# Moving the row-factor and finishing steps of the first adjacency product one block later

A Trainium2 kernel in raw Bass, reviewed for correctness before it was run.

## The reference

~~~python
import numpy as np
import jax
import jax.numpy as jnp
def _softmax(x, axis=-1):
    return jax.nn.softmax(x, axis=axis)
def _gelu(x):
    return jax.nn.gelu(x, approximate=True)
def _silu(x):
    return jax.nn.silu(x)
def _sigmoid(x):
    return jax.nn.sigmoid(x)
def _layernorm(x, axis=-1, eps=1e-05):
    m = jnp.mean(x, axis=axis, keepdims=True)
    v = jnp.var(x, axis=axis, keepdims=True)
    return (x - m) / jnp.sqrt(v + eps)
def _scatter_add(tgt, idx, src, axis=0):
    return tgt.at[idx].add(src)
def _segment_sum(src, seg, n):
    return jax.ops.segment_sum(src, seg, n)
kernel_name = 'mk_adj_resnorm_d2_adj_r2_e434e1'
def setup_inputs(seed: int=0):
    np.random.seed(seed)
    _w = jnp.asarray
    def _rec_inputs():
        import jax
        import jax.numpy as jnp
        _gk = jax.random.key(seed)
        x = -0.0004776 + 1.001 * jax.random.normal(jax.random.fold_in(_gk, 1), (2048, 512), jnp.float32)
        _a = jax.random.bernoulli(jax.random.fold_in(_gk, 2), 0.00390625, (2048, 2048))
        _a = jnp.logical_or(_a, jnp.eye(2048, dtype=bool))
        _af = _a.astype(jnp.float32)
        adj = _af
        return (x, adj)
    x, adj = _rec_inputs()
    def _L0_gnn_setup():
        import jax, jax.numpy as jnp
        import numpy as np
        N, H, E, HEADS = (1500, 512, 10000, 8)
        DK = H // HEADS
        key = jax.random.key(seed)
        k1, k2, k3, k4 = jax.random.split(key, 4)
        inst_feature = jax.random.normal(k1, (N, H), dtype=jnp.float32)
        rel_pair_index = jax.random.randint(k2, (E, 2), 0, N, dtype=jnp.int64)
        agg = jnp.zeros((N, N), dtype=jnp.float32)
        agg = agg.at[rel_pair_index[:, 0], rel_pair_index[:, 1]].set(1.0)
        agg = agg.at[jnp.arange(N), jnp.arange(N)].set(1.0)
        std = float(np.sqrt(2.0 / (H + DK)))
        Wq = jax.random.normal(k3, (H, H), dtype=jnp.float32) * std
        Wk = jax.random.normal(k4, (H, H), dtype=jnp.float32) * std
        bq = jnp.zeros((H,), dtype=jnp.float32)
        bk = jnp.zeros((H,), dtype=jnp.float32)
        return {'inst_feature': inst_feature, 'aggregator_matrix': agg, 'rel_pair_index': rel_pair_index, 'Wq': Wq, 'bq': bq, 'Wk': Wk, 'bk': bk}
    _L0_gnn_all = _L0_gnn_setup()
    _L0_gnn_in = {k: v for k, v in _L0_gnn_all.items() if k in ('rel_pair_index', 'Wq', 'bq', 'Wk', 'bk')}
    del _L0_gnn_all
    def _L1_gnn_setup():
        import jax, jax.numpy as jnp
        import numpy as np
        N = 4096
        D = 512
        def adjacent_mat(adj):
            adj = adj + jnp.eye(adj.shape[0], dtype=adj.dtype)
            deg = jnp.sum(adj, axis=1)
            dinv = jnp.where(deg > 0, deg ** (-0.5), 0.0).astype(adj.dtype)
            return dinv[:, None] * adj * dinv[None, :]
        key = jax.random.key(seed)
        k1, k2 = jax.random.split(key)
        x = jax.random.normal(k1, (N, D), dtype=jnp.float32)
        Coefficient2 = 1e-08 * jnp.ones((N, N), dtype=jnp.float32)
        A = jax.random.uniform(k2, (N, N), dtype=jnp.float32)
        return {'x': x, 'Coefficient2': Coefficient2, 'A': A}
    _L1_gnn_all = _L1_gnn_setup()
    _L1_gnn_in = {k: v for k, v in _L1_gnn_all.items() if k in ()}
    del _L1_gnn_all
    return {'x': x, 'adj': adj, 'L0_gnn_rel_pair_index': _L0_gnn_in['rel_pair_index'], 'L0_gnn_Wq': _L0_gnn_in['Wq'], 'L0_gnn_bq': _L0_gnn_in['bq'], 'L0_gnn_Wk': _L0_gnn_in['Wk'], 'L0_gnn_bk': _L0_gnn_in['bk']}
def reference(x, adj, L0_gnn_rel_pair_index, L0_gnn_Wq, L0_gnn_bq, L0_gnn_Wk, L0_gnn_bk):
    import jax
    import jax.numpy as jnp
    def _L0_gnn_ref(inst_feature, aggregator_matrix, rel_pair_index, Wq, bq, Wk, bk):
        import jax, jax.numpy as jnp
        import numpy as np
        N, H, E, HEADS = (1500, 512, 10000, 8)
        DK = H // HEADS
        n = inst_feature.shape[0]
        sub = rel_pair_index[:, 0]
        obj = rel_pair_index[:, 1]
        q = (inst_feature[sub] @ Wq.T + bq).reshape(-1, HEADS, DK)
        k = (inst_feature[obj] @ Wk.T + bk).reshape(-1, HEADS, DK)
        att = ((q * k).sum(-1) / np.sqrt(DK)).T.astype(inst_feature.dtype)
        scores = jnp.zeros((HEADS, n, n), dtype=inst_feature.dtype)
        scores = scores.at[:, sub, obj].set(att)
        mask = (1.0 - aggregator_matrix).astype(bool)
        scores = jnp.where(mask[None], -jnp.inf, scores)
        di = jnp.arange(n)
        scores = scores.at[:, di, di].set(1e-07)
        attn = jax.nn.softmax(scores, axis=2)
        aggregator_factor = attn.sum(axis=0) / HEADS
        return aggregator_factor @ inst_feature
    def _L1_gnn_ref(x, Coefficient2, A):
        import jax, jax.numpy as jnp
        import numpy as np
        N = 4096
        D = 512
        def adjacent_mat(adj):
            adj = adj + jnp.eye(adj.shape[0], dtype=adj.dtype)
            deg = jnp.sum(adj, axis=1)
            dinv = jnp.where(deg > 0, deg ** (-0.5), 0.0).astype(adj.dtype)
            return dinv[:, None] * adj * dinv[None, :]
        A_c = jax.lax.stop_gradient(A)
        adj = adjacent_mat((A_c + A_c.T) * 0.5)
        y = Coefficient2 @ adj
        y = y @ x
        return y
    x = _layernorm(x + _L0_gnn_ref(x, adj, L0_gnn_rel_pair_index, L0_gnn_Wq, L0_gnn_bq, L0_gnn_Wk, L0_gnn_bk), axis=-1)
    x = _layernorm(x + _L1_gnn_ref(x, adj, adj), axis=-1)
    return x
_drawn_inputs = setup_inputs
def setup_inputs(seed=0):
    import zlib
    import numpy as np
    out = dict(_drawn_inputs(seed))
    spreads = {'L0_gnn_bq': (0.0, 2.0), 'L0_gnn_bk': (0.0, 2.0)}
    factors = {'L0_gnn_Wq': 17.029, 'L0_gnn_Wk': 18.457}
    for name, (base, spread) in spreads.items():
        noise = np.random.default_rng([zlib.crc32(name.encode()), seed]).standard_normal(out[name].shape)
        drawn = base * np.exp(spread * noise) if base else spread * noise
        out[name] = jnp.asarray(drawn.astype(out[name].dtype))
    for name, factor in factors.items():
        out[name] = (out[name] * factor).astype(out[name].dtype)
    return out
~~~

## The kernel before

This version passed the check below.

Parts that the change does not touch are left out, as marked.

~~~python
import concourse.bass as bass
from concourse import mybir
from contextlib import ExitStack
def gnn_resnorm_kernel(nc: bass.Bass, x: bass.AP, adj: bass.AP, pairs: bass.AP, wq: bass.AP, bq: bass.AP,
                       wk: bass.AP, bk: bass.AP, out: bass.AP):
    f32, f16, i32 = mybir.dt.float32, mybir.dt.float16, mybir.dt.int32
    u8, u16 = mybir.dt.uint8, mybir.dt.uint16
    ALU, ACT, AX = mybir.AluOpType, mybir.ActivationFunctionType, mybir.AxisListType
    SIZE = {f32: 4, f16: 2, i32: 4, u8: 1}
    N, D = x.shape
    E = pairs.shape[0]
    P, HEADS, DK = 128, 8, 64
    NB, KB = N // P, D // P
    EC = 80
    EP = E // EC
    HI, LO = P, N // P
    G4, G8 = EC // 4, EC // 8
    NV = HEADS + 1
    SS = 2.0 ** 9
    MAGIC = 1.5 * 2.0 ** 23
    XS, WS, VS, ZS, AS = 2.0 ** 4, 2.0 ** 6, 2.0 ** 10, 2.0 ** 5, 2.0 ** 14
    EPS, DIAG = 1e-5, 1e-7
    LASTCOL = EC - 1
    COLUMN_GROUPS = [(0, 1), (1, 8)] + [(c, c + 8) for c in range(8, EC, 8)]
    FEW = 8
    K = 1024
    LOG_N, LOG_P, LOG_LO = 11, 7, 4
    assert EP * EC == E and EP <= P and HEADS * DK == D and HI * LO == N
    assert (1 << LOG_N, 1 << LOG_P, 1 << LOG_LO) == (N, P, LO)
    deg_tab = nc.dram_tensor("deg_tab", (N,), f32).ap()
    piece_tab = nc.dram_tensor("piece_tab", (2 * EP, 10), f32).ap()
    ctx = ExitStack()
    with ctx:
        ARENA = 212800
        arena = ctx.enter_context(nc.sbuf_tensor("arena", [P, ARENA], u8))
        ps = ctx.enter_context(nc.psum_tensor("ps", [P, 8, 512], f32))
        def place(first, shape, dt, end=None):
            n = SIZE[dt]
            for s in shape[1:]:
                n *= s
            assert first % 4 == 0 and first + n <= (end or ARENA), (first, n)
            v = arena[0:shape[0], first:first + n].bitcast(dt)
            names = "abcde"[:len(shape) - 1]
            if len(shape) > 2:
                v = v.rearrange(f"p ({' '.join(names)}) -> p {' '.join(names)}",
                                **{c: s for c, s in zip(names[1:], shape[2:])})
            return v
        def row_of(first, end):
            here = [first]
            def take(shape, dt=f32):
                v = place(here[0], shape, dt, end)
                n = SIZE[dt]
                for s in shape[1:]:
                    n *= s
                here[0] += (n + 3) // 4 * 4
                return v
            return take
        def packed(v, *dims):
            names = "abcdef"[:len(v.shape) - 1]
            n = 1
            for m in dims:
                n *= m
            flat = v.rearrange(f"p {' '.join(names)} -> p ({' '.join(names)})")[:, 0:n]
            names = "abcdef"[:len(dims)]
            return flat.rearrange(f"p ({' '.join(names)}) -> p {' '.join(names)}",
                                  **{a: m for a, m in zip(names[1:], dims[1:])})
        def sem(name):
            return ctx.enter_context(nc.semaphore(name))
        sym8 = place(0, [P, NB, N], u8)
        bias_in = place(32 * K, [P, 2, D], f32)
        bias_hi, bias_mid = place(36 * K, [P, 2, D], f16), place(38 * K, [P, 2, D], f16)
        adjT8 = place(32 * K, [P, NB, N], u8)
        xf = place(64 * K, [P, NB, D], f32)
        t_ = row_of(64 * K, 92 * K)
        cnt, incl = t_([P, LO, EC]), t_([P, LO, EC])
        tab = t_([P, EC, 3, LO], f16)
        picked = t_([EP, 2, 8 * 3 * LO])
        posf = t_([EP, EC, 3])
        restart = t_([P, LO, EC], f16)
        hotlo = t_([EP, EC, LO], f16)
        rank, junk = t_([EP, EC]), t_([P, P], f16)
        payhot = place(64 * K, [EP, EC, 2, EC], f16)
        acc = place(64 * K, [P, NB, D], f32)
        vhl = place(64 * K, [P, NB, 2, D], f16)
        e_ = row_of(80 * K, 112 * K)
        att = e_([EP, HEADS, EC])
        flagF, flagB = e_([EP, NV, EC], f16), e_([EP, NV, EC], f16)
        val, scF, scB = e_([EP, NV, EC]), e_([EP, NV, EC]), e_([EP, NV, EC])
        arg = e_([EP, 3, HEADS, EC])
        obj, weight = (e_([EP, EC]) for _ in range(2))
        selF, selL, tmpE = (e_([EP, EC]) for _ in range(3))
        subI = e_([EP, EC], i32)
        firstE = e_([EP, EC])
        row_parts, row_vals = e_([EP, EC, 5], f16), e_([EP, 2, EC])
        sums = e_([EP, 3, EC])
        x_first = e_([EP, D])
        piece, totals = e_([EP, 2, 10]), e_([EP, 2, NV])
        before16, before = e_([EP, 2, 4], f16), e_([EP, 2])
        x1 = place(96 * K, [P, NB, D], f32)
        wT = place(112 * K, [P, 2, KB, 2, D], f16)
        adj_in = place(96 * K, [P, 2, N], f32)
        deghot = place(92 * K, [EP, EC, EC], f16)
        xhl = place(128 * K, [P, NB, 2, D], f16)
        hot = place(160 * K, [EP, EC, HI], f16)
        tgt = place(160 * K, [EP, EC, EP], f16)
        rec = place(160 * K, [EP, 2 * EP, 10], f32)
        recprod = place(170 * K, [EP, NV, 2 * EP], f32)
        edge_x = place(160 * K, [EP, 2, 2, D], f32)
        edge_xT = place(168 * K, [P, 2, KB, 2, EP], f16)
        query = place(172 * K, [EP, D], f32)
        onehot = [place(b, [EP, NB, P], f16) for b in (160 * K, 166 * K)]
        y_ = [place(b, [EP, 2, D], f16) for b in (164 * K, 170 * K)]
        x_more = place(172 * K, [EP, D], f32)
        res = place(174 * K, [P, 2, D], f32)
        w_in = place(180 * K, [P, 2, KB, D], f32)
        hotT = place(180 * K, [P, EC, EP], f16)
        b_ = row_of(180 * K, 180 * K + 20000)
        prod = b_([EP, 2, D])
        b_([P, 4, D])
        stages = [place(b, [P, 2, NB, P], f16) for b in (184 * K, 166 * K)]
        staged16 = [stages[n // 2][:, n % 2] for n in range(4)]
        eqs = b_([EP, 2, 2 * EP])
        shift = b_([EP, EP + 1], f16)[:, 0:EP]
        same_row, sums16, ends = b_([EP, 2, 2, EP], f16), b_([EP, 2, 2, NV], f16), b_([EP, 2, NV])
        x_slots = [place(b, [P, 2, D], f32) for b in (180 * K, 192 * K)]
        xt = [x_slots[n // 2][:, n % 2] for n in range(4)]
        k_ = row_of(180 * K + 20000, ARENA)
        raw = k_([EP, EC, 2], i32)
        q32 = raw.rearrange("p c f -> p (c f)").bitcast(f32)
        tcol, tpart = q32[:, 0:EC], q32[:, EC:2 * EC]
        adj_idx, valid = k_([EP, EC], i32), k_([EP, EC])
        key, key16 = k_([EP, EC]), k_([EP, EC], f16)
        payload = k_([EP, 3, EC])
        corrE, sub, objI = valid, adj_idx.bitcast(f32), key.bitcast(i32)
        off, tot = k_([P, LO]), k_([P, LO])
        rowsum, adjii, degm, dinv, diag1, vscale, zscale, base = (k_([P, NB]) for _ in range(8))
        degr = k_([P, LO])
        row_got = k_([P, NB, 5])
        stat, mean_var = k_([P, 2, 8]), k_([P, 2, 2])
        neg_blocks, sub_in_block = k_([P, NB]), k_([EP, NB])
        rowtot, spread = k_([P, 1]), k_([P, 2])
        ones, width, perwidth, widthI = k_([P, 1]), k_([P, 1]), k_([P, 1]), k_([P, 1], i32)
        aoff, placed = spread[:, 0:1], spread[:, 1:2]
        ident32, upper = k_([P, P]), k_([P, P])
        ident16, iota = k_([P, P], f16), k_([P, P], f16)
        lower, const16 = k_([EP, EP + 1], f16), k_([P, P], f16)
        zeros = k_([P, LO])
        bias16 = k_([P, 2, D], f16)
        s_const = sem("constants")
        s_raw, s_w, s_b = sem("pairs_loaded"), sem("w_loaded"), sem("bias_loaded")
        s_x = [sem(f"x_loaded{n}") for n in range(4)]
        s_width, s_symadd, s_symsum, s_symdiag = sem("width"), sem("sym_added"), sem("sym_summed"), sem("sym_diagonal")
        s_attz = sem("attention_cleared")
        s_bias, s_idx, s_valid = sem("bias_split"), sem("adj_index"), sem("adj_picked")
        s_dve = sem("dve_chain")
        s_hot, s_group, s_hotT, s_rank = sem("hot_built"), sem("key_group"), sem("hotT_copied"), sem("ranked")
        s_cnt, s_rowtot, s_aoff = sem("counts_copied"), sem("row_totals"), sem("row_offsets")
        s_tab, s_pick, s_pickmul, s_picked = sem("table"), sem("pick_product"), sem("pick_mul"), sem("picked")
        s_columns, s_objhot, s_tgt = sem("column_one_hots"), sem("obj_one_hots"), sem("target_one_hots")
        s_degreehot = sem("degree_one_hots")
        s_onehots, s_perm, s_permcopied = sem("payload_one_hots"), sem("permuted"), sem("permuted_copied")
        s_tr, s_trhi, s_trlo = sem("transposed"), sem("transposed_hi"), sem("transposed_lo")
        s_adj = [sem(f"adj_loaded{n}") for n in range(2)]
        s_adjrow, s_fill, s_drain = sem("adj_rows_kept"), sem("stream_filled"), sem("stream_drained")
        s_degm, s_degst, s_degr = sem("degrees"), sem("degrees_stored"), sem("degrees_by_row")
        s_eidx, s_before16, s_before = sem("edge_indices"), sem("last_edges"), sem("edge_before")
        s_edgex = [sem(f"edge_x_gathered{n}") for n in range(2)]
        s_prod, s_att = sem("products"), sem("attention")
        s_edgeT, s_edgehi, s_edgelo = sem("edge_x_transposed"), sem("edge_x_hi"), sem("edge_x_lo")
        s_projected, s_query = sem("queries_and_keys"), sem("query_copied")
        s_xhi, s_xlo = sem("x_hi"), sem("x_lo")
        s_piece, s_pst = sem("pieces"), sem("pieces_stored")
        s_ends, s_sumparts, s_totals = sem("end_rows"), sem("end_sums"), sem("end_totals")
        s_rec = sem("pieces_spread")
        s_args, s_exp = sem("exponents"), sem("exponentials")
        s_st0, s_st1, s_mm1, s_acc = sem("adj_staged_by_scalar"), sem("adj_staged_by_pool"), sem("adj_x_product"), sem("adj_x_kept")
        s_xfirst, s_xmore = sem("x_rows_first_column"), sem("x_rows_more_columns")
        s_rel, s_onehot, s_parts = sem("sub_in_block"), sem("row_one_hot"), sem("row_parts")
        s_rowmm, s_rowadd = sem("row_values"), sem("row_values_added")
        s_base, s_x1init, s_more = sem("row_factors"), sem("x_in_x1"), sem("more_columns_added")
        s_morerel, s_moreoh, s_morehi, s_morey = (sem("more_sub_in_block"), sem("more_one_hot"), sem("more_rows_hi"),
                                                  sem("more_rows"))
        s_moremm, s_moreadd = sem("more_product"), sem("more_added")
        s_y0hi, s_y0, s_mmc = sem("corrected_rows_hi"), sem("corrected_rows"), sem("correction_product")
        s_xt = [sem(f"x_tile{n}") for n in range(4)]
        s_accx, s_res1, s_ln1 = sem("acc_with_x"), sem("residual1"), sem("ln1_chain")
        s_x1, s_vhi, s_vlo = sem("x1"), sem("v_hi"), sem("v_lo")
        s_st2, s_mm2, s_zhi, s_zlo = sem("sym_staged"), sem("sym_product"), sem("z_hi"), sem("z_lo")
        s_st3, s_mm3, s_ln3, s_y = sem("adj_staged"), sem("adj_product"), sem("ln3_chain"), sem("y")
        s_inv1, s_inv3 = sem("inverse_deviation1"), sem("inverse_deviation3")
        s_out = [sem(f"out_stored{n}") for n in range(2)]
        s_pool, s_res3 = sem("pool_chain"), sem("residual3")
        s_deg, s_degroot, s_vscale = sem("symmetric_degrees"), sem("degree_roots"), sem("v_scale")
        s_var1, s_root1, s_var3, s_root3 = sem("variance1"), sem("deviation1"), sem("variance3"), sem("deviation3")
        FIELDS = (2, 3)
        ps_hotT = [ps[:, n, :].bitcast(f16).rearrange("p (u e) -> p u e", u=8) for n in (1, 2)]
        ps_cnt = ps[:, 5:8, :].rearrange("p b c -> p (b c)")
        TRANSPOSES = 2 * KB
        CHUNKS = 4
        def chunks(W):
            size = EC // CHUNKS
            return [(k, first, min(first + size, W)) for k, first in enumerate(range(0, W, size))]
        QUARTERS = 4 * NB
        EXP_AT, TOTALS_AT, FACTORS_AT, FINISH_FROM = 3, 4, 5, 7
        SUMS_AT = {0: (0, 3), 1: (3, 6), 2: (6, 9), 3: (9, 11), 4: (11, 14), 5: (14, NB)}
        X1_AT = {FACTORS_AT: (0, 6), FACTORS_AT + 1: (6, NB)}
        CORR_BANKS, SYM_BANKS, ADJ_BANKS = (0, 1, 4, 5), (6, 7, 2, 3), (0, 1, 4, 5)
        FINISH_AT = {n: [] for n in range(NB)}
        for b in range(NB):
            FINISH_AT[max(FINISH_FROM + b // 2, b)].append(b)
        x_rows = x.rearrange("(b p) d -> p b d", p=P)
        adj_rows = adj.rearrange("(b p) j -> b p j", p=P)
        xb_rows = x.rearrange("(b p) d -> b p d", p=P)
        out_rows = out.rearrange("(b p) d -> b p d", p=P)
        block = ctx.enter_context(nc.Block())
        @block.sync
        def _(sp):
            def load_adj(b):
                sp.dma_start(adj_in[:, b % 2], adj_rows[b]).then_inc(s_adj[b % 2], 16)
            sp.dma_start(raw, pairs.rearrange("(p c) f -> p c f", p=EP)).then_inc(s_raw, 16)
            sp.dma_start(bias_in[:, 0], bk.partition_broadcast(P)).then_inc(s_b, 16)
            sp.dma_start(bias_in[:, 1], bq.partition_broadcast(P)).then_inc(s_b, 16)
            sp.dma_start(w_in[:, 0], wk.rearrange("(b p) d -> p b d", p=P)).then_inc(s_w, 16)
            sp.dma_start(w_in[:, 1], wq.rearrange("(b p) d -> p b d", p=P)).then_inc(s_w, 16)
            load_adj(0)
            load_adj(1)
            for b in range(0, NB, 4):
                sp.dma_start(xf[:, b:b + 4], x_rows[:, b:b + 4]).then_inc(s_x[b // 4], 16)
            for b in range(2, NB):
                sp.wait_ge(s_fill, 4 * (b - 1))
                sp.wait_ge(s_adjrow, b - 1)
                load_adj(b)
            sp.wait_ge(s_degm, 1)
            with nc.allow_non_contiguous_dma("2048 single values"):
                sp.dma_start(deg_tab.rearrange("(b p) -> p b", p=P), degm).then_inc(s_degst, 16)
            sp.wait_ge(s_degst, 16)
            sp.dma_start(degr, deg_tab.rearrange("(a b) -> a b", b=LO)).then_inc(s_degr, 16)
            sp.wait_ge(s_piece, 1)
            sp.dma_start(piece_tab.rearrange("(p k) v -> p k v", k=2), piece).then_inc(s_pst, 16)
            sp.wait_ge(s_pst, 16)
            sp.dma_start(rec.rearrange("p q v -> p (q v)"),
                         piece_tab.rearrange("q v -> (q v)").partition_broadcast(EP)).then_inc(s_rec, 16)
            for b in range(NB):
                if b == 2:
                    sp.wait_ge(s_parts, 1)
                if b >= 4:
                    sp.wait_ge(s_x1init, b - 3)
                sp.dma_start(xt[b % 4], xb_rows[b]).then_inc(s_xt[b % 4], 16)
            for n in range(2):
                sp.wait_ge(s_out[n], 16 * (NB // 2))
        @block.gpsimd
        def _(pool):
            chain = [0]
            def link(ins):
                chain[0] += 1
                ins.then_inc(s_pool, 1)
                pool.wait_ge(s_pool, chain[0])
            link(nc.gpsimd.memset(zeros, 0.0))
            link(nc.gpsimd.iota(neg_blocks, pattern=[[-P, NB]], base=0, channel_multiplier=0,
                                allow_small_or_imprecise_dtypes=True))
            link(nc.gpsimd.memset(ident32, 0.0))
            link(nc.gpsimd.affine_select(out=ident32, in_=ident32, compare_op=ALU.not_equal, fill=1.0, base=0,
                                         pattern=[[-1, P]], channel_multiplier=1))
            link(nc.gpsimd.tensor_copy(ident16, ident32))
            link(nc.gpsimd.iota(iota, pattern=[[1, P]], base=0, channel_multiplier=0,
                                allow_small_or_imprecise_dtypes=True))
            link(nc.gpsimd.memset(lower, 1.0))
            link(nc.gpsimd.affine_select(out=lower, in_=lower, compare_op=ALU.is_gt, fill=0.0, base=0,
                                         pattern=[[-1, EP + 1]], channel_multiplier=1))
            link(nc.gpsimd.memset(upper, 1.0))
            link(nc.gpsimd.affine_select(out=upper, in_=upper, compare_op=ALU.is_gt, fill=0.0, base=0,
                                         pattern=[[1, P]], channel_multiplier=-1))
            link(nc.gpsimd.memset(const16, XS * WS))
            link(nc.gpsimd.memset(ones, 1.0))
            nc.gpsimd.memset(bias16, 0.0).then_inc(s_const, 1)
            pool.wait_ge(s_idx, 1)
            adj_flat = adj.rearrange("i (j o) -> (i j) o", o=1)
            for c in range(EC):
                pool.indirect_dma_start(valid[:, c:c + 1], None, adj_flat,
                                        bass.IndirectOffsetOnAxis(ap=adj_idx[:, c:c + 1], axis=0)).then_inc(s_valid, 16)
            def times_obj(n, W):
                hots = packed(payhot, W, 2, W)
                for k, a, z in chunks(W):
                    pool.wait_ge(s_columns, CHUNKS * n + k + 1)
                    nc.gpsimd.tensor_tensor(hots[:, a:z, 1], hots[:, a:z, 0],
                                            payload[:, 1, a:z].unsqueeze(2).to_broadcast([EP, z - a, W]),
                                            ALU.mult).then_inc(s_objhot, 1)
            times_obj(0, EC)
            pool.wait_ge(s_width, 1)
            filled = pool.value_load(widthI[0:1, 0:1], min_val=1, max_val=EC)
            with pool.If(filled > FEW):
                times_obj(1, EC)
            with pool.Else():
                times_obj(1, FEW)
            pool.wait_ge(s_eidx, 1)
            def gather(first, end):
                for c in range(first, end):
                    if c >= 2:
                        pool.wait_ge(s_edgeT, 2 * c - 2)
                    for w, at in ((0, objI), (1, subI)):
                        pool.indirect_dma_start(edge_x[:, c % 2, w], None, x,
                                                bass.IndirectOffsetOnAxis(ap=at[:, c:c + 1], axis=0)).then_inc(s_edgex[c % 2], 16)
            gather(*COLUMN_GROUPS[0])
            pool.indirect_dma_start(x_first, None, x,
                                    bass.IndirectOffsetOnAxis(ap=objI[:, 0:1], axis=0)).then_inc(s_xfirst, 16)
            for first, end in COLUMN_GROUPS[1:]:
                with pool.If(filled > first):
                    gather(first, end)
            def stage(b, s):
                nc.gpsimd.tensor_copy(staged16[s], adjT8[:, :, bass.ds(b * P, P)]).then_inc(s_st1, 1)
            def stage_even(first, end):
                with pool.Fori(first, end - 1, 2) as b0:
                    pool.wait_ge(s_mm1, b0 - 1)
                    stage(b0, 0)
            stage(1, 1)
            stage_even(2, FINISH_FROM + 3)
            pool.wait_ge(s_base, 1)
            for first, end in COLUMN_GROUPS[1:]:
                with pool.If(filled > first):
                    for c in range(first, end):
                        if c > 1:
                            pool.wait_ge(s_morey, c - 1)
                        pool.indirect_dma_start(x_more, None, x,
                                                bass.IndirectOffsetOnAxis(ap=objI[:, c:c + 1], axis=0)).then_inc(s_xmore, 16)
            stage_even(FINISH_FROM + 3, NB)
            with pool.Fori(0, NB - 1, 2) as b0:
                for s in range(2):
                    pool.wait_ge(s_y, b0 + s + 1)
                    pool.dma_start(out_rows[b0 + s], xt[s]).then_inc(s_out[s], 16)
        @block.tensor
        def _(pe):
            def sort_groups(n, W):
                if n:
                    pe.wait_ge(s_permcopied, n)
                    pe.wait_ge(s_hotT, G4 * n)
                for g in range(W // 4):
                    for k, a, _z in chunks(W):
                        if a == 4 * g:
                            pe.wait_ge(s_hot, CHUNKS * n + k + 1)
                    if g >= 2:
                        pe.wait_ge(s_hotT, G4 * n + g - 1)
                    if g >= 2:
                        pe.wait_ge(s_rank, G4 * n + g - 1)
                    for u in range(4):
                        c = 4 * g + u
                        nc.tensor.transpose(ps_hotT[g % 2][:, u, 0:EP], hot[:, c], ident16[0:EP, 0:EP])
                        nc.tensor.matmul(ps_cnt[:, c * LO:(c + 1) * LO], hot[:, c], hotlo[:, c], start=True, stop=True)
                        r = nc.tensor.matmul(ps[0:EP, 3 + g % 2, u * P:u * P + EP],
                                             key16[:, c:c + 1].to_broadcast([EP, EP]), ident16[0:EP, 0:EP],
                                             start=True, stop=True)
                    r.then_inc(s_group, 1)
            def sort_offsets(n):
                pe.wait_ge(s_rowtot, n + 1)
                nc.tensor.matmul(ps[:, 3, 0:1], upper, rowtot, start=True, stop=True)
                nc.tensor.matmul(ps[:, 3, 1:2], rowtot.to_broadcast([P, P]), ones, start=True, stop=True).then_inc(s_aoff, 1)
            def sort_pick(n, W, fields):
                pe.wait_ge(s_tab, n + 1)
                pe.wait_ge(s_hotT, G4 * n + W // 4)
                for g in range(W // 8):
                    if g >= 2:
                        pe.wait_ge(s_pickmul, G8 * n + g - 1)
                    for u in range(8):
                        c = 8 * g + u
                        r = nc.tensor.matmul(ps[0:EP, 3 + g % 2, u * fields * LO:(u + 1) * fields * LO], hotT[:, c],
                                             tab[:, c, 0:fields].rearrange("p f b -> p (f b)"), start=True, stop=True)
                    r.then_inc(s_pick, 1)
            def sort_permute(n, W, fields):
                hots, degree = packed(payhot, W, 2, W), packed(deghot, W, W)
                for c in range(W):
                    for k, a, _z in chunks(W):
                        if a == c:
                            pe.wait_ge(s_tgt, CHUNKS * n + k + 1)
                            pe.wait_ge(s_onehots, CHUNKS * n + k + 1)
                    r = nc.tensor.matmul(ps[0:EP, 5, 0:2 * W], tgt[:, c], hots[:, c].rearrange("p f c -> p (f c)"),
                                         start=c == 0, stop=c == W - 1)
                    if fields == 3:
                        r = nc.tensor.matmul(ps[0:EP, 6, 0:W], tgt[:, c], degree[:, c],
                                             start=c == 0, stop=c == W - 1)
                r.then_inc(s_perm, 1)
            def sort(n, W):
                sort_groups(n, W)
                sort_offsets(n)
                sort_pick(n, W, FIELDS[n])
                sort_permute(n, W, FIELDS[n])
            pe.wait_ge(s_const, 1)
            pe.wait_ge(s_w, 32)
            for g in range(TRANSPOSES):
                for u in range(4):
                    r = nc.tensor.transpose(ps[:, g % 8, u * P:(u + 1) * P],
                                            w_in[:, g // KB, u, (g % KB) * P:(g % KB + 1) * P], ident32)
                r.then_inc(s_tr, 1)
            pe.wait_ge(s_bias, 1)
            pe.wait_ge(s_trhi, TRANSPOSES)
            pe.wait_ge(s_trlo, TRANSPOSES)
            for i in range(QUARTERS):
                b, q = divmod(i, 4)
                if q == 0:
                    pe.wait_ge(s_adj[b % 2], 16 * (b // 2 + 1))
                if i >= 4:
                    pe.wait_ge(s_drain, i - 3)
                for u in range(4):
                    j = 4 * q + u
                    r = nc.tensor.transpose(ps[:, q, u * P:(u + 1) * P], adj_in[:, b % 2, j * P:(j + 1) * P], ident32)
                r.then_inc(s_fill, 1)
# ... lines 405 to 467 left out
            for n in range(NB):
# ... lines 469 to 482 left out
                if n == 0:
                    for first, end in COLUMN_GROUPS[1:]:
                        with pe.If(columns > first):
                            project(first, end)
                if n == TOTALS_AT:
                    end_totals()
                if n == FACTORS_AT:
                    pe.wait_ge(s_parts, 1)
                    row_values(0)
                    for first, end in COLUMN_GROUPS[1:]:
                        with pe.If(columns > first):
                            for c in range(first, end):
                                row_values(c)
                if n == FINISH_FROM - 1:
                    for first, end in COLUMN_GROUPS[1:]:
                        with pe.If(columns > first):
                            for c in range(first, end):
                                more_corrections(c)
                if n == FINISH_FROM:
                    pe.wait_ge(s_more, 1)
                    pe.wait_ge(s_y0, 1)
# ... lines 504 to 509 left out
            EARLY = NB - 4
# ... lines 511 to 543 left out
        def _(act):
# ... lines 545 to 608 left out
            for n in range(NB):
# ... lines 610 to 612 left out
                if n in SUMS_AT:
                    act.wait_ge(s_symadd, 1)
                    sum_rows(*SUMS_AT[n])
                if n == EXP_AT:
                    act.wait_ge(s_args, 1)
                    with act.If(columns > FEW):
# ... lines 619 to 622 left out
                if n in X1_AT:
                    act.wait_ge(s_base, 1)
                    start_x1(*X1_AT[n])
                if n == FACTORS_AT:
                    act.wait_ge(s_deg, 1)
                    nc.scalar.activation(dinv, dinv, ACT.Sqrt).then_inc(s_degroot, 1)
                if n == FINISH_FROM:
                    act.wait_ge(s_vscale, 1)
                if n == NB - 2:
# ... lines 632 to 662 left out
        def _(dve):
            V = nc.vector
# ... lines 665 to 901 left out
            def softmax(W):
# ... lines 903 to 920 left out
                def row_maxima():
                    scan_both(HEADS, ALU.max)
                    T = fwd[:, 0:HEADS]
# ... lines 924 to 1097 left out
_INS = ['x', 'adj', 'L0_gnn_rel_pair_index', 'L0_gnn_Wq', 'L0_gnn_bq', 'L0_gnn_Wk', 'L0_gnn_bk']
_OUTS = [((2048, 512), 'float32')]
def kernel(**inputs):
# ... lines 1101 to 1106 left out
    for name in _INS:
        a = _np.ascontiguousarray(inputs[name])
        arrays[f"in_{name}_dram"] = a
        args.append(nc.dram_tensor(f"in_{name}_dram", a.shape, _mybir.dt.from_np(a.dtype), kind="ExternalInput").ap())
    for i, (shape, dtype) in enumerate(_OUTS):
        dt = _mybir.dt.from_np(_np.dtype(dtype))
        args.append(nc.dram_tensor(f"out_{i}_dram", shape, dt, kind="ExternalOutput").ap())
# ... lines 1114 to 1117 left out
~~~

## The change

The first product, adj times x, runs over 16 row blocks, and the softmax row factors and corrections are slotted between its blocks. The change moves the row-factor step from block 5 to block 6 and the start of the finishing work from block 7 to block 8. The softmax chain on the Vector engine then gets one more block of matmul time before the tensor engine waits for it. Every other schedule point that derives from these two constants follows them.

~~~diff
--- before.py
+++ after.py
@@ -200,9 +200,9 @@
         def chunks(W):
             size = EC // CHUNKS
             return [(k, first, min(first + size, W)) for k, first in enumerate(range(0, W, size))]
         QUARTERS = 4 * NB
-        EXP_AT, TOTALS_AT, FACTORS_AT, FINISH_FROM = 3, 4, 5, 7
+        EXP_AT, TOTALS_AT, FACTORS_AT, FINISH_FROM = 3, 4, 6, 8
         SUMS_AT = {0: (0, 3), 1: (3, 6), 2: (6, 9), 3: (9, 11), 4: (11, 14), 5: (14, NB)}
         X1_AT = {FACTORS_AT: (0, 6), FACTORS_AT + 1: (6, NB)}
         CORR_BANKS, SYM_BANKS, ADJ_BANKS = (0, 1, 4, 5), (6, 7, 2, 3), (0, 1, 4, 5)
         FINISH_AT = {n: [] for n in range(NB)}
~~~

## The check

The check is the build for the chip, then a run in the instruction-level simulator with its race detector on. The run must end, and the outputs must be finite and agree with the reference within bounds. The ways it can end:

A. it passes
B. a data race: two accesses to the same memory (SBUF, PSUM or DRAM) that nothing orders, a PSUM bank conflict among them
C. a semaphore race: a wait that different increments can meet, or an increment or clear that is not ordered with a wait and can change what the wait sees
D. deadlock or hang: instructions wait on each other for ever, whether the build finds the cycle, the simulator stops, or the run times out
E. NaN or inf turns up in an output or on the way
F. wrong values: finite, but they differ from the reference by more than the check allows
G. a read of memory that was never written or still holds another tile's data, or an access out of bounds
H. the build refuses the kernel: no space, an operand or instruction that the hardware rules do not allow, or a check of the builder such as low-precision accumulation
I. the chip stops the program with an error

## The review, before the run

The edit changes two constants, so the review follows visible uses of `FACTORS_AT` and `FINISH_FROM`.

**`FINISH_AT`.** `max(FINISH_FROM + b // 2, b)` now gives 8 for blocks 0 and 1, and so on up to 15 for blocks 14 and 15. The largest key is 15, so all keys exist and every block is finished once. Safe.

**`X1_AT`.** The keys become 6 and 7, with the same ranges (0, 6) and (6, 16), each still after `act.wait_ge(s_base, 1)`. SP's `s_x1init` waits still see 16 blocks. Safe.

**Memory reuse.** `acc` starts at 64K with 2 KiB per block, so block 8 is the first to reach the softmax scratch at 80K. PE still waits on `s_more` and `s_y0`, now at n = 8, after that block's product, so this wait does not cover block 8 itself. `x1` from 96K overlays `arg`, `row_parts` and `x_first`. The visible guard, `s_base`, is unchanged, but the rest of that ordering is in omitted lines.

**`more_corrections` at n = 7.** Pool must first stage block 8, which needs `s_mm1 >= 7`. Blocks 0 to 6 are issued before PE reaches that step, so no cycle arises there.

**Pool staging, the place that deserves the least trust.** The helper is `with pool.Fori(first, end - 1, 2) as b0`, with body `pool.wait_ge(s_mm1, b0 - 1)` and `stage(b0, 0)`. It steps by two from `first`, so it visits even blocks only when `first` is even. The second call is `stage_even(FINISH_FROM + 3, NB)`.

- Before: `stage_even(2, 10)` visits 2, 4, 6, 8 and `stage_even(10, 16)` visits 10, 12, 14. With `stage(1, 1)`, Pool raises `s_st1` 1 + 4 + 3 = 8 times.
- After: `stage_even(2, 11)` is `Fori(2, 10, 2)`, visiting 2, 4, 6, 8. `stage_even(11, 16)` is `Fori(11, 15, 2)`, visiting 11 and 13. Pool raises `s_st1` 1 + 4 + 2 = 7 times.

Blocks 10, 12 and 14 are never staged by Pool, and blocks 11 and 13 go into the slot meant for even blocks. No other visible code raises `s_st1`.

The PE waits are in omitted lines, but Pool's division of work fixes the natural count: even block n needs `s_st1 >= n / 2 + 1`. Block 8 needs 5, which arrives.

Block 10 needs 6. Pool supplies it after `s_mm1 >= 10`, when blocks 0 to 9 are done, so PE proceeds with the columns of block 11 in slot 0. Block 12 needs 7, supplied after `s_mm1 >= 12` with the columns of block 13.

Block 14 needs 8, and no eighth increment exists. Pool has moved on to its output loop, where it waits on `s_y`, which the later products must produce. PE therefore waits for Pool's staging while Pool waits for the final output. The other engines stall behind them, and SP ends waiting on `s_out`.

**Competing outcomes.** The stale columns in blocks 10 and 12 would be wrong values, but the comparison is reached only if the run ends.

Slot 0 is not raced. The write for 11 waits until block 8 has been consumed, and the write for 13 waits until block 10 has been consumed.

If `Fori` included its end, the first loop would also visit 10 and wait for `s_mm1 >= 9` before serving the `x_more` gathers. PE needs those gathers at n = 7 when there is more than one column, which is also a cycle.

**Build.** Both loops have constant bounds and positive trip counts, and no shape or allocation changes. A refusal is unlikely.

**Numerics.** Nothing in the arithmetic changes.

Chances: A 4%, B 3%, C 1%, D 86%, E 0.5%, F 4%, G 0.5%, H 0.5%, I 0.5%.

Forecast: D

## The result

The version deadlocked.

~~~text
DeadlockException: Deadlock detected!
simulate(): machine quiescent with 8 timeline(s) still parked — deadlock:
  core 0 I-12134: parked on SemWait { wait: SyncWait { sync_type: semaphore, id: 169, ant_name: Some("adj_staged_by_pool"), wait_mode: sem_ge_imm, wait_value: Some(8), wait_reg: None }, receive_overhead_ns: 12 }
  core 0 I-13968: parked on SemWait { wait: SyncWait { sync_type: semaphore, id: 170, ant_name: Some("adj_x_product"), wait_mode: sem_ge_imm, wait_value: Some(15), wait_reg: None }, receive_overhead_ns: 8 }
  core 0 I-13970: parked on DeviceAcquire { device: Engine { engine: Activation, component: WAIT_STAGE }, role: OTHER, parts: DeviceParts { mask: 65535, mode: 0 } }
  core 0 I-143: parked on SemWait { wait: SyncWait { sync_type: semaphore, id: 211, ant_name: Some("out_stored0"), wait_mode: sem_ge_imm, wait_value: Some(128), wait_reg: None }, receive_overhead_ns: 0 }
  core 0 I-20573: parked on SemWait { wait: SyncWait { sync_type: semaphore, id: 190, ant_name: Some("correction_product"), wait_mode: sem_ge_imm, wait_value: Some(13), wait_reg: None }, receive_overhead_ns: 7 }
  core 0 I-20575: parked on DeviceAcquire { device: Engine { engine: DVE, component: WAIT_STAGE }, role: OTHER, parts: DeviceParts { mask: 65535, mode: 0 } }
  core 0 I-20576: parked on DeviceAcquire { device: Engine { engine: DVE, component: WAIT_STAGE }, role: OTHER, parts: DeviceParts { mask: 65535, mode: 0 } }
  core 0 I-20953: parked on SemWait { wait: SyncWait { sync_type: semaphore, id: 208, ant_name: Some("y"), wait_mode: sem_ge_reg, wait_value: None, wait_reg: Some("Pool_tmp_1440") }, receive_overhead_ns: 8 }
  The program has branches, so an instruction said to be still to come may never run.
  Core 0: PE is stuck at I-12134 (EventSemaphore, just before kernel.py:480): adj_staged_by_pool (Sem169) is 7 and must be >= 8. Everything found on this core that adds to it has run; PL I-1428 (TensorCopy, kernel.py:310) is the last in program order.
  Core 0: DVE is stuck at I-20573 (TensorScalarPtr, kernel.py:1061): correction_product (Sem190) is 12 and must be >= 13. PE I-12169 (Matmult, kernel.py:508) would add 1, but comes 34 instructions after I-12134, where PE is stuck; 3 more instructions would add to it.
  Core 0: PL is stuck at I-20953 (FusedRegOps, just before kernel.py:329): y (Sem208) is 0 and must be >= 1. DVE I-20765 (TensorScalarPtr, kernel.py:1052) would add 1, but comes 71 instructions after I-20573, where DVE is stuck; 7 more instructions would add to it.
[cut]
~~~

## The repair

A later version passed the same check. Against the failing version:

~~~diff
--- before.py
+++ after.py
@@ -195,19 +195,19 @@
         FIELDS = (2, 3)
         ps_hotT = [ps[:, n, :].bitcast(f16).rearrange("p (u e) -> p u e", u=8) for n in (1, 2)]
         ps_cnt = ps[:, 5:8, :].rearrange("p b c -> p (b c)")
         TRANSPOSES = 2 * KB
         CHUNKS = 4
         def chunks(W):
             size = EC // CHUNKS
             return [(k, first, min(first + size, W)) for k, first in enumerate(range(0, W, size))]
         QUARTERS = 4 * NB
-        EXP_AT, TOTALS_AT, FACTORS_AT, FINISH_FROM = 3, 4, 6, 8
+        EXP_AT, TOTALS_AT, FACTORS_AT, FINISH_FROM = 3, 4, 6, 7
         SUMS_AT = {0: (0, 3), 1: (3, 6), 2: (6, 9), 3: (9, 11), 4: (11, 14), 5: (14, NB)}
         X1_AT = {FACTORS_AT: (0, 6), FACTORS_AT + 1: (6, NB)}
         CORR_BANKS, SYM_BANKS, ADJ_BANKS = (0, 1, 4, 5), (6, 7, 2, 3), (0, 1, 4, 5)
         FINISH_AT = {n: [] for n in range(NB)}
         for b in range(NB):
             FINISH_AT[max(FINISH_FROM + b // 2, b)].append(b)
         x_rows = x.rearrange("(b p) d -> p b d", p=P)
         adj_rows = adj.rearrange("(b p) j -> b p j", p=P)
         xb_rows = x.rearrange("(b p) d -> b p d", p=P)
~~~

## Why

**The fault.** The edit moved `FINISH_FROM` from 7 to 8. That constant also sets the split point between Pool's two staging calls, `stage_even(2, FINISH_FROM + 3)` and `stage_even(FINISH_FROM + 3, NB)`. The helper is `with pool.Fori(first, end - 1, 2) as b0:` and never checks that `first` is even. With 7 the split is 10. With 8 it is 11, and the second call then steps over odd numbers.

**The count.** `stage` raises `s_st1` ("adj_staged_by_pool") by one per call.

- With split 10: `stage(1, 1)`, then 2, 4, 6, 8, then 10, 12, 14. That is 1 + 4 + 3 = 8.
- With split 11: `stage(1, 1)`, then `Fori(2, 10, 2)` gives 2, 4, 6, 8, then `Fori(11, 15, 2)` gives 11, 13. That is 1 + 4 + 2 = 7.

The tool reports "adj_staged_by_pool (Sem169) is 7 and must be >= 8". The value 7 also shows that `Fori` excludes its end. An inclusive end would add 10 to the first loop and 15 to the second, giving 9.

**Who waits for whom.** In Pool's program both staging calls stand before the output loop, which begins with `pool.wait_ge(s_y, b0 + s + 1)`. Pool has finished staging and is parked at that wait, with `s_y` at 0.

PE is parked at I-12134 for the eighth staging increment. No instruction still holds one: "Everything found on this core that adds to it has run". This is a missing producer rather than two engines in the wrong order.

The rest follows from PE:

- DVE, at I-20573, needs `correction_product` at 13. PE I-12169 would raise it, 34 instructions after I-12134.
- Pool needs `s_y`, which DVE I-20765 would raise, after I-20573.
- The wait for `out_stored0` at 128 needs Pool's stores.

The value 12 of `correction_product` fits PE stopped in trip 14. With `FINISH_FROM` at 8, `FINISH_AT` puts two blocks in each of trips 8 to 13, twelve in all. The pending wait for `adj_x_product` at 15 fits as well, since it asks for a fifteenth product. PE's own wait line is not printed, but all three numbers agree.

**A second effect, hidden by the hang.** Pool never staged blocks 10, 12 and 14. By the count, the sixth and seventh increments came with the columns of blocks 11 and 13 in slot 0. Supplying one extra increment would end this wait and leave wrong operands (not run).

**The repair.** Only `FINISH_FROM` goes back to 7. The split is 10 again, the second loop visits 10, 12, 14, and the count is 8 with the right block each time. This is a cure for that value, since every even block from 2 to 14 is staged. It does not harden the helper: an odd split would fail again.

`FACTORS_AT` stays at 6 in the repaired version, which passed. Moving the row-factor step, and with it the `X1_AT` keys, is therefore not the cause.

To keep `FINISH_FROM` at 8, the split could be rounded down to an even number, 10 (not run). Rounding up to 12 would make Pool wait for `s_mm1` at 9 before the `x_more` gathers, which by the printed lines PE's `more_corrections` step in trip 7 may need first (not run).

## On a chip

A chip would hang too, because no instruction remains that can raise `adj_staged_by_pool` to 8. This rests on the code's counts, on the wait for 8 that the tool printed and on the Trainium skill's "Debugging Trainium Hangs", which lists unsatisfiable semaphore waits among the causes of a kernel hang. No chip run is shown.

## The review in hindsight

The forecast was D, and the cause it named is the one the tool reports. The deciding step was to follow `FINISH_FROM` beyond the block schedule to `stage_even(FINISH_FROM + 3, NB)` and list the loop's values: "`stage_even(11, 16)` is `Fori(11, 15, 2)`, visiting 11 and 13". The total of 7 against 8, the stop at block 14 and Pool waiting on `s_y` all match the report.

Two small points. The review left open whether `Fori` includes its end; the reported 7 settles that it does not. It also wrote of "stale columns in blocks 10 and 12", although by its own count these are the columns of blocks 11 and 13, put there in place of the right ones.

## What to carry to other kernels

When a schedule constant changes, find every expression that uses it, including loop bounds on other engines. If such a bound starts a loop with a step above one, list the values visited before and after, and compare the number of increments with the largest wait. Check also which item each increment stands for: here the count was short by one, and two of the increments that did arrive stood for the wrong blocks.
